# A change to a kernel

A Trainium2 kernel in raw Bass for eight cores. Each change is traced through the code before it is run; then its result is given, and at the end why.

## The inputs

From the reference program:

~~~python
kernel_name = 'mk_prb_d1_jaxref_1024_361a39'
def setup_inputs(seed: int = 0):
    np.random.seed(seed)
    _w = jnp.asarray
    def _L0_attn_setup():
        import jax, jax.numpy as jnp
        import numpy as np
        D_MODEL = 1024
        D_STATE = 128
        BATCH = 8
        SEQ = 4096
        key = jax.random.key(seed)
        ks = jax.random.split(key, 10)
        s = 0.1
        return {'x': jax.random.normal(ks[0], (BATCH, SEQ, D_MODEL), dtype=jnp.float32), 'Wi': jax.random.normal(ks[1], (D_STATE, D_MODEL), dtype=jnp.float32) * 0.02, 'bi': jnp.zeros((D_STATE,), dtype=jnp.float32), 'Ws': jax.random.normal(ks[2], (D_STATE, D_MODEL), dtype=jnp.float32) * 0.02, 'bs': jnp.zeros((D_STATE,), dtype=jnp.float32), 'Wo': jax.random.normal(ks[3], (D_MODEL, D_STATE), dtype=jnp.float32) * 0.02, 'bo': jnp.zeros((D_MODEL,), dtype=jnp.float32), 'A': jax.random.normal(ks[4], (D_STATE, D_STATE), dtype=jnp.float32) * s, 'B': jax.random.normal(ks[5], (D_STATE, D_STATE), dtype=jnp.float32) * s, 'C': jax.random.normal(ks[6], (D_STATE, D_STATE), dtype=jnp.float32) * s}
    _L0_attn_in = _L0_attn_setup()
    def _L0_ffn_setup():
        import jax, jax.numpy as jnp
        import numpy as np
        B, S, H, E, I, K = (2, 2048, 1024, 8, 1024, 2)
        ALPHA, LIMIT = (1.702, 7.0)
        key = jax.random.key(seed)
        ks = jax.random.split(key, 5)
        sc = 0.02
        return {'hidden_states': jax.random.normal(ks[0], (B, S, H), jnp.float32), 'router_weight': jax.random.normal(ks[1], (H, E), jnp.float32) * sc, 'gate_up_proj': jax.random.normal(ks[2], (E, H, 2 * I), jnp.float32) * sc, 'gate_up_proj_bias': jnp.zeros((E, 2 * I), jnp.float32), 'down_proj': jax.random.normal(ks[3], (E, I, H), jnp.float32) * sc, 'down_proj_bias': jnp.zeros((E, H), jnp.float32)}
    _L0_ffn_in = _L0_ffn_setup()
    _d = {
        "L0_attn_x": _L0_attn_in["x"],
        "L0_attn_Wi": _L0_attn_in["Wi"],
        "L0_attn_bi": _L0_attn_in["bi"],
        "L0_attn_Ws": _L0_attn_in["Ws"],
        "L0_attn_bs": _L0_attn_in["bs"],
        "L0_attn_Wo": _L0_attn_in["Wo"],
        "L0_attn_bo": _L0_attn_in["bo"],
        "L0_attn_A": _L0_attn_in["A"],
        "L0_attn_B": _L0_attn_in["B"],
        "L0_attn_C": _L0_attn_in["C"],
        "L0_ffn_router_weight": _L0_ffn_in["router_weight"],
        "L0_ffn_gate_up_proj": _L0_ffn_in["gate_up_proj"],
        "L0_ffn_gate_up_proj_bias": _L0_ffn_in["gate_up_proj_bias"],
        "L0_ffn_down_proj": _L0_ffn_in["down_proj"],
        "L0_ffn_down_proj_bias": _L0_ffn_in["down_proj_bias"],
    }
    _x0 = _d["L0_attn_x"]
    _d["L0_attn_x"] = jax.random.normal(jax.random.fold_in(jax.random.key(seed), 1), (2, 8192, 1024), dtype=_x0.dtype)
    del _x0
    return _d
~~~

## The kernel

This version passes the check below. Parts that the changes do not touch are left out, as marked.

~~~python
import numpy as np
import concourse.bass as bass
import concourse.mybir as mybir
from contextlib import ExitStack
from concourse.bass_utils import run_bass_kernel_spmd
F32 = mybir.dt.float32
BF16 = mybir.dt.bfloat16
I32 = mybir.dt.int32
U32 = mybir.dt.uint32
AX = mybir.AxisListType.X
ALU = mybir.AluOpType
ACT = mybir.ActivationFunctionType
DM = 1024
NTOK = 2048
W = 128
LCH = 32
NCH = NTOK // LCH
WCH = 96
WOFF = W - WCH
NSTEP = WCH + LCH
TW = W + NTOK
NDC = DM // 128
NT = NTOK // 128
NEXP = 8
NI = 1024
EPS = 1e-5
ALPHA = 1.702
LIMIT = 7.0
NB = 39
GR = 3
NG = NB // GR
NR = 3
GUS = 2 * NI * NDC
GH = GUS // 2
DNS = NI * NDC
BIG = 4096.0
UNITS = 9
PRE = (8, 4, 4, 4)
NPRE = sum(PRE)
YS_S = UNITS * (NG - 1) + 1
W11_S = YS_S + 4
TURNS = (0, 1, 2, 3, 4, 6, 5, 7, 8)
class Count:
    def __init__(self, engine):
        self.engine = engine
        self.values = {}
    def inc(self, ins, sem):
        self.values[sem.name] = self.values.get(sem.name, 0) + 1
        ins.then_inc(sem, 1)
        return sem, self.values[sem.name]
    def after(self, mark):
        self.engine.wait_ge(mark[0], mark[1])
def build_nc():
    nc = bass.Bass("TRN2", target_bir_lowering=False)
    def din(name, shape):
        return nc.dram_tensor(name, shape, F32, kind="ExternalInput").ap()
# ... lines 57 to 65 left out
    d_WoT = din("WoT", [128, DM])
# ... lines 67 to 72 left out
    d_rc = din("consts", [128, 192])
    d_W0 = din("W0", [NEXP * 128, GUS // 2])
    d_W1 = din("W1", [NEXP * 128, GUS // 2])
    d_Wd = din("Wd", [NEXP * 128, DNS])
    d_y = nc.dram_tensor("y", [NTOK, DM], F32, kind="ExternalOutput").ap()
    d_z = nc.dram_tensor("z", [NB * 128, DM], BF16, kind="Internal").ap()
    d_xn = nc.dram_tensor("xn", [NTOK, DM], BF16, kind="Internal").ap()
    d_gub = nc.dram_tensor("gub", [3, 128, 128], BF16, kind="Internal").ap()
    d_bo = nc.dram_tensor("bo3", [3, 128, 8], BF16, kind="Internal").ap()
    wgu_at = -(-nc.sbuf_base // 32) * 32
    wd_at = wgu_at + 2 * NR * GUS
    with ExitStack() as es:
        def sb(name, shape, dt):
            return es.enter_context(nc.sbuf_tensor(name, shape, dt))
        def ps(name, shape, dt):
            return es.enter_context(nc.psum_tensor(name, shape, dt))
        def sem(name):
            return es.enter_context(nc.semaphore(name))
        wgu = sb("wgu", [128, NR * GUS], BF16)
        wd = sb("wd", [128, NR * DNS], BF16)
        xg = sb("xg", [128, GR, DM], BF16)
        mix = sb("mix", [128, 13 * 512], BF16)
        actT = sb("actT", [128, GR, DM], BF16)
        zbuf = sb("zbuf", [128, 3, DM], BF16)
        SPb = sb("SPb", [128, 1 + TW], BF16)
        Dt = sb("Dt", [128, TW + LCH], BF16)
        G = sb("G", [128, NTOK], BF16)
# ... lines 100 to 105 left out
        sI32 = sb("sI32", [128, 128], F32)
        sWoT = sb("sWoT", [128, DM], BF16)
        sWr = sb("sWr", [128, NDC, 8], BF16)
        sbi = sb("sbi", [128, 1], F32)
        sbs = sb("sbs", [128, 1], F32)
        brow = sb("brow", [128, 2 * NI], BF16)
        sdm = sb("sdm", [128, 1], F32)
        bpart = sb("bpart", [128, 3, 136], BF16)
        stri = sb("stri", [128, 2, 128], BF16)
        ones = sb("ones", [128, 128], BF16)
        rc = sb("rc", [128, 192], F32)
        bn = sb("bn", [128, 4, 2, 6], F32)
        mv = sb("mv", [128, 4, 2], F32)
        sd = sb("sd", [128, 4, 2], F32)
        epst = sb("epst", [128, 1], F32)
        ohm = sb("ohm", [128, NT, 8], BF16)
        wtm = sb("wtm", [128, NT, 11], F32)
        vals = sb("vals", [128, 2, NT, 4], BF16)
        gidx = sb("gidx", [128, NB], U32)
        zidx = sb("zidx", [128, 2, NT], U32)
        wsl = sb("wsl", [128, NB], F32)
        rgt = sb("rgt", [128, 2, NB], U32)
        ohe = sb("ohe", [128, NB], BF16)
        lx0 = sb("lx0", [128, NG, NR], U32)
        lxd = sb("lxd", [128, NG, NR], U32)
        pgu = [ps("pg0", [128, 512], F32), ps("pu0", [128, 512], F32),
               ps("pg1", [128, 512], F32), ps("pu1", [128, 512], F32)]
        py = [ps("py0", [128, 512], F32), ps("py1", [128, 512], F32)]
        ptr = ps("ptr", [128, 1024], BF16)
        pch = ps("pch", [128, 512], F32)
        xln = wgu[:, GUS:3 * GUS].bitcast(F32)
        xwt = G[:].bitcast(F32)
        xfm = wd[:, DNS:2 * DNS].rearrange("p (t d f) -> p t d f", d=NDC, f=128)
        u_bf = wd[:, 2 * DNS:2 * DNS + TW]
        tmp = wd[:, 2 * DNS + TW:3 * DNS].bitcast(F32)
        tmpi = wd[:, 2 * DNS + TW:3 * DNS].bitcast(I32)
        def tm(lo, shape, of=tmp):
            n = 1
            for k in shape:
                n *= k
            names = "abc"[:len(shape)]
            flat = of[:, lo:lo + n]
            if len(shape) == 1:
                return flat
            return flat.rearrange("p (%s) -> p %s" % (" ".join(names), " ".join(names)),
                                  **{x: k for x, k in zip(names, shape)})
        r8 = [tm(128 * i, [NT, 8]) for i in range(3)]
# ... lines 153 to 158 left out
        sloti = tm(928, [2, NT], tmpi)
        ex8 = tm(960, [4, 16])
        cmpk = tm(1024, [8, 15])
        fj = tm(1152, [4, NB])
        ge = tm(1312, [NB, 9])
        li24 = tm(1664, [NB, 8])
        pm_sb = tm(1984, [2, NB, 2])
        gexp = tm(2144, [NG, 9])
        gev = tm(2272, [NG, 9])
        lis = tm(2400, [NG, NR])
        bsrc = tm(2144, [136])
        brest = tm(2304, [136])
        el_g = [mix[:, 512 * i:512 * (i + 1)] for i in range(2)]
        el_s = [mix[:, 512 * i:512 * (i + 1)] for i in range(2, 4)]
        el_u = [mix[:, 512 * i:512 * (i + 1)] for i in range(4, 7)]
        xT = mix[:, 3584:3584 + GR * DM].rearrange("p (i f) -> p i f", f=DM)
        ohp = mix[:, 0:4096].rearrange("p (k t f) -> p k t f", k=2, f=128)
        eqb = mix[:, 4096:4096 + 32 * NB].rearrange("p (i b) -> p i b", b=NB)
        rmap = wgu[:, 2 * GUS + GH:2 * GUS + GH + 32 * NB * 4].rearrange("p (w i b v) -> p w i b v", w=2, b=NB, v=2)
        sWiT = actT[:, 0].rearrange("p (d f) -> p d f", f=128)
        sWsT = actT[:, 1].rearrange("p (d f) -> p d f", f=128)
        sdbo = brow[0:11, 0:DM]
        sgub = brow[32:56, :]
        ys_bf = SPb[:, 0:NTOK]
        w11 = Dt[0:11, 0:NTOK]
        Dl = Dt[:, 0:TW].rearrange("p (l c) -> p l c", c=TW // LCH)
        pxt = [ptr[:], py[1][:].bitcast(BF16)]
        plog = pgu[3][:, 0:128].rearrange("p (t e) -> p t e", e=8)
        prank = py[0][:, 0:128].rearrange("p (t e) -> p t e", e=8)
        ptot = py[0][:, 128:256].rearrange("p (t e) -> p t e", e=8)
        pmap = pgu[2][:, 0:NB * 4].rearrange("p (w b v) -> p w b v", w=2, v=2)
        def XN(t):
            if t == NT:
                return xg[:, 0]
            return wgu[:, t * DM:(t + 1) * DM] if t < 8 else wd[:, (t - 8) * DM:(t - 7) * DM]
        def XR(t):
            at = (t // 4) * GUS + (t % 4) * 2 * DM if t < 12 else GH + (t - 12) * 2 * DM
            return wgu[:, at:at + 2 * DM].bitcast(F32)
        def ZR(t, k):
            at = (1 + t % 8 // 4) * GUS + GH + (t % 4 * 2 + k) * DM
            return wgu[:, at:at + DM]
        def X(t):
            return xwt if t == NT else xln[:, t * DM:(t + 1) * DM]
        s_eye = sem("s_eye")
        s_wr = sem("s_wr")
        s_proj = sem("s_proj")
        s_const = sem("s_const")
        s_late = sem("s_late")
        s_db = sem("s_db")
        s_x = [sem("s_x%d" % i) for i in range(NT + 1)]
        s_bsrc = sem("s_bsrc")
        s_bout = sem("s_bout")
        s_bias = sem("s_bias")
        s_xnd = [sem("s_xnd%d" % i) for i in range(2)]
        s_w0 = sem("s_w0")
        s_w1 = sem("s_w1")
        s_wd = sem("s_wd")
        s_l0 = sem("s_l0")
        s_l1 = sem("s_l1")
        s_ld = sem("s_ld")
        s_xg = [sem("s_xg%d" % i) for i in range(3)]
        s_z = [sem("s_z%d" % i) for i in range(3)]
        s_zr = [sem("s_zr%d" % i) for i in range(8)]
        s_y = sem("s_y")
        s_xp = sem("s_xp")
        s_xt = sem("s_xt")
        s_mu = sem("s_mu")
        s_ms = sem("s_ms")
        s_md = sem("s_md")
        s_log = sem("s_log")
        s_rank = sem("s_rank")
        s_map = sem("s_map")
        s_gu = sem("s_gu")
        s_ta = sem("s_ta")
        s_dn = sem("s_dn")
        s_tx = sem("s_tx")
        s_mstep = sem("s_mstep")
        s_mw = sem("s_mw")
        s_mys = sem("s_mys")
        s_cmb = sem("s_cmb")
        s_std = sem("s_std")
        s_xfm = sem("s_xfm")
        s_u = sem("s_u")
        s_sp = sem("s_sp")
        s_sigw = sem("s_sigw")
        s_ae = sem("s_ae")
        s_sig = sem("s_sig")
        s_yev = sem("s_yev")
        s_step = sem("s_step")
        s_w11 = sem("s_w11")
        s_ys = sem("s_ys")
        s_v = sem("s_v")
        s_init = sem("s_init")
        s_split = sem("s_split")
        s_var = sem("s_var")
        s_xn = sem("s_xn")
        s_rstd = sem("s_rstd")
        s_D = sem("s_D")
        s_dw = sem("s_dw")
        s_cnt = sem("s_cnt")
        s_ohp = sem("s_ohp")
        s_idx = sem("s_idx")
        s_tab = sem("s_tab")
        s_lx = sem("s_lx")
        s_wtm = sem("s_wtm")
        s_gate = sem("s_gate")
        s_up = sem("s_up")
        s_tw = sem("s_tw")
        s_act = sem("s_act")
        s_xT = sem("s_xT")
        s_state = sem("s_state")
        s_out = sem("s_out")
        block = es.enter_context(nc.Block())
        N_CONST = 7
        XND = 16 * NT // 2
        def normalised(e, t):
            e.wait_ge(s_xp if t % 2 else s_xn, t // 2 + 1)
        @block.gpsimd
        def _(g):
            last_token = g.to_reg(NTOK - 1)
            last_slot = g.to_reg(NB * 128 - 1)
            last_weight = g.to_reg(NEXP * 128 - 1)
            g.dma_start(sI16[:], d_eye).then_inc(s_eye, 16)
            g.dma_start(sWr[:], d_Wr).then_inc(s_wr, 16)
            for dst, src in [(sWiT, d_WiT), (sWsT, d_WsT), (sbi[:], d_bi), (sbs[:], d_bs)]:
                g.dma_start(dst, src).then_inc(s_proj, 16)
            for dst, src in [(sAT[:], d_AT), (sBT[:], d_BT), (sCT[:], d_CT), (sdm[:], d_dmask),
                             (stri[:], d_tri), (rc[:], d_rc), (sI32[:], d_eye)]:
                g.dma_start(dst, src).then_inc(s_const, 16)
            g.wait_ge(s_init, 6)
            g.dma_start(brow[0:8, 0:DM], d_dbr).then_inc(s_db, 16)
            for t in range(1, NT, 2):
                g.wait_ge(s_rstd, t // 2 + 1)
                g.tensor_scalar(XN(t), X(t), mv[:, t % 4, 0:1], sd[:, t % 4, 1:2],
                                ALU.subtract, ALU.mult).then_inc(s_xp, 1)
            g.wait_ge(s_x[NT], 16)
            g.wait_ge(s_xnd[0], XND)
            g.wait_ge(s_xt, NT // 2)
            g.dma_start(wgu[:, 0:GH], d_W0[0:128, :]).then_inc(s_w0, 16)
            g.dma_start(wgu[:, GH:GUS], d_W1[0:128, :]).then_inc(s_w1, 16)
            def gather(j):
                if j == 0:
                    g.wait_ge(s_idx, 2)
                    g.wait_ge(s_xt, NT + 1)
                    g.wait_ge(s_xnd[1], XND)
                if j >= GR:
                    g.wait_ge(s_tx, j - GR + 1)
                g.indirect_dma_start(out=xg[:, j % GR], out_offset=None, in_=d_xn,
                                     in_offset=bass.IndirectOffsetOnAxis(ap=gidx[:, j:j + 1], axis=0),
                                     bounds_check=last_token, oob_is_err=True).then_inc(s_xg[j % GR], 16)
            def load(dst, src, index, k, arrived):
                for place in range(1 if k == 0 else 0, NR):
                    g.indirect_dma_start(out=dst(place), out_offset=None, in_=src,
                                         in_offset=bass.IndirectOffsetOnAxis(ap=index[:, k, place:place + 1], axis=0),
                                         bounds_check=last_weight, oob_is_err=False).then_inc(arrived, 16)
            def load0(k):
                if k == 0:
                    g.wait_ge(s_lx, 1)
                    normalised(g, NT)
                    normalised(g, NT - 1)
                else:
                    g.wait_ge(s_gu, 6 * k - 3)
                load(lambda p: wgu[:, p * GUS:p * GUS + GH], d_W0, lx0, k, s_l0)
            def load1(k):
                if k > 0:
                    g.wait_ge(s_gu, 6 * k)
                load(lambda p: wgu[:, p * GUS + GH:(p + 1) * GUS], d_W1, lx0, k, s_l1)
            def loadd(k):
                if k == 0:
                    g.wait_ge(s_log, NT)
                    g.wait_ge(s_ms, 5)
                    g.wait_ge(s_md, 5)
                    g.wait_ge(s_lx, 2)
                    g.wait_ge(s_wtm, 1)
                else:
                    g.wait_ge(s_dn, 6 * k)
                load(lambda p: wd[:, p * DNS:(p + 1) * DNS], d_Wd, lxd, k, s_ld)
            for i in range(GR):
                gather(i)
            load0(0)
            load1(0)
            g.dma_start(wd[:, 0:DNS], d_Wd[0:128, :]).then_inc(s_wd, 16)
            g.dma_start(sWoT[:], d_WoT).then_inc(s_late, 16)
            loadd(0)
            for k in range(1, NG):
                for i in range(GR):
                    gather(GR * k + i)
                load0(k)
                load1(k)
                loadd(k)
            g.wait_ge(s_gu, 6 * NG)
            for i in range(3):
                g.wait_ge(s_z[i], 16 * NG)
            for i in range(NT):
                if i >= 8:
# ... lines 354 to 359 left out
        def _(s):
            s.dma_start(bsrc, d_bias).then_inc(s_bsrc, 16)
            for t in range(NT):
                s.dma_start(X(t), d_xm[t * 128:(t + 1) * 128, :]).then_inc(s_x[t], 16)
            s.dma_start(X(NT), d_xw[:, :]).then_inc(s_x[NT], 16)
            s.wait_ge(s_split, 3)
            for k in range(3):
                s.dma_start(d_gub[k], bpart[:, k, 0:128]).then_inc(s_bout, 16)
                s.dma_start(d_bo[k], bpart[:, k, 128:136]).then_inc(s_bout, 16)
            s.wait_ge(s_bout, 96)
            s.wait_ge(s_init, 6)
            s.dma_start(sgub, d_gub.rearrange("k (e c) f -> (k e) (c f)", e=8)).then_inc(s_bias, 16)
            s.dma_start(brow[8:11, 0:DM], d_bo.rearrange("k p f -> k (p f)")).then_inc(s_bias, 16)
            def z_out(b):
                s.wait_ge(s_yev, 2 * (b + 1))
                s.dma_start(d_z[b * 128:(b + 1) * 128, :], zbuf[:, b % 3]).then_inc(s_z[b % 3], 16)
            for b in range(NB - GR):
                z_out(b)
            for i in range(NT):
                if i == 0:
                    s.wait_ge(s_gu, 6 * NG - 3)
                if i == 12:
                    s.wait_ge(s_gu, 6 * NG)
                s.dma_start(XR(i), d_xm[i * 128:(i + 1) * 128, :]).then_inc(s_x[i], 16)
            for b in range(NB - GR, NB):
                z_out(b)
            for i in range(NT):
                s.wait_ge(s_out, 2 * (i + 1))
                s.dma_start(d_y[i * 128:(i + 1) * 128, :], XR(i)).then_inc(s_y, 16)
            s.wait_ge(s_y, 16 * NT)
        @block.tensor
        def _(t):
            lowered = t.get_value_cache()
            def load_offset(name, table, top):
                reg = t.alloc_register(name)
                t.reg_load(reg, table)
                return reg, t.snap(reg, donate=True, min_val=0, max_val=2 * top,
                                   guaranteed_mod_val=0, out_of_modulus=1024)
            def ring_matmul(out, lhs, tile, at, value, o, start, stop):
                rhs = tile[:, bass.ds((value + 2 * o) // 2, 512)]
                ins = t.matmul(out, lhs, rhs, start=start, stop=stop, skip_group_check=True)
                t.free_register(lowered.lower(rhs.offset * 2 + at))
                return ins
            def x_transposes(tc):
                normalised(t, tc)
                if tc < 2:
                    t.wait_ge(s_eye, 16)
                else:
                    t.wait_ge(s_xfm, tc - 1)
                for dc in range(NDC):
                    ins = t.transpose(pxt[tc % 2][:, dc * 128:(dc + 1) * 128],
                                      XN(tc)[:, dc * 128:(dc + 1) * 128], sI16[:])
                ins.then_inc(s_xt, 1)
            def logits(tc):
                t.wait_ge(s_xfm, tc + 1)
                if tc == 0:
                    t.wait_ge(s_wr, 16)
                for dc in range(NDC):
                    ins = t.matmul(plog[:, tc, :], xfm[:, tc % 8, dc, :], sWr[:, dc, :],
                                   start=(dc == 0), stop=(dc == NDC - 1), skip_group_check=True)
                ins.then_inc(s_log, 1)
# ... lines 421 to 487 left out
            def token_map(k):
                t.wait_ge(s_ohp, 2 + 2 * k)
                for i in range(k * NT, (k + 1) * NT):
                    ins = t.matmul(pmap[:, 0].rearrange("p b v -> p (b v)"), ohp[:, k, i % NT, :],
                                   rmap[:, 0, i].rearrange("p b v -> p (b v)"),
                                   start=(i == 0), stop=(i == 2 * NT - 1), skip_group_check=True)
                ins.then_inc(s_map, 1)
            def weight_map():
                t.wait_ge(s_ohp, 6)
                for i in range(2 * NT):
                    ins = t.matmul(pmap[:, 1].rearrange("p b v -> p (b v)"), ohp[:, i // NT, i % NT, :],
                                   rmap[:, 1, i].rearrange("p b v -> p (b v)"),
                                   start=(i == 0), stop=(i == 2 * NT - 1), skip_group_check=True)
                ins.then_inc(s_map, 1)
# ... lines 502 to 510 left out
            def bank_free(k, turn):
                if turn > 0 and TURNS[turn - 1] >= 6 and k == NG - 1:
                    turn -= 1
                if turn == 0:
                    t.wait_ge(s_xT, 3 * k + 3)
                elif TURNS[turn - 1] < 6:
                    t.wait_ge(s_ae, 6 * k + TURNS[turn - 1] + 1)
                else:
                    t.wait_ge(s_xT, 3 * (k + 1) + TURNS[turn - 1] - 5)
            def x_group(k, i):
                t.wait_ge(s_xg[i], 16 * (k + 1))
                if k > 0:
                    bank_free(k - 1, TURNS.index(6 + i))
                elif i == 0:
                    t.wait_ge(s_xfm, NT + 1)
                else:
                    t.wait_ge(s_xT, i)
                for q in range(NDC):
                    ins = t.transpose(ptr[:, q * 128:(q + 1) * 128], xg[:, i, q * 128:(q + 1) * 128], sI16[:])
                ins.then_inc(s_tx, 1)
            def act_group(k, u):
                bank_free(k, TURNS.index(u))
                t.wait_ge(s_act, 6 * k + u + 1)
                for q in range(4):
                    ins = t.transpose(ptr[:, q * 128:(q + 1) * 128],
                                      el_u[u % 3][:, q * 128:(q + 1) * 128], sI16[:])
                ins.then_inc(s_ta, 1)
# ... lines 538 to 560 left out
            def combine(n):
                i, h = divmod(n, 2)
                cols = slice(h * 512, (h + 1) * 512)
                if n == 0:
                    t.wait_ge(s_w11, 4)
                    t.wait_ge(s_ys, 4)
                    t.wait_ge(s_late, 16)
                    t.wait_ge(s_up, 6 * NG)
                if n >= 4:
                    t.wait_ge(s_out, n - 3)
# ... lines 571 to 580 left out
            def gate_up(k, u):
# ... lines 582 to 584 left out
                if k == 0:
                    if i == 0:
                        t.wait_ge(s_w1 if h else s_w0, 16)
                    elif i == 1:
                        t.wait_ge(s_l1 if h else s_l0, 32)
                elif i == 0:
                    t.wait_ge(s_l1 if h else s_l0, 16 * (2 + NR * k))
                if h == 0:
                    t.wait_ge(s_xT, j + 1)
# ... lines 594 to 617 left out
            def down(k, i):
                j = GR * k + i
                unit = 6 + i
                if k == 0:
                    if i == 0:
                        t.wait_ge(s_wd, 16)
                    elif i == 1:
                        t.wait_ge(s_ld, 32)
                elif i == 0:
                    t.wait_ge(s_ld, 16 * (2 + NR * k))
                reg, at = load_offset("dn%d" % j, rgt[0:1, 1, j:j + 1], (NR - 1) * DNS)
                for n in range(2):
                    if j > 0:
                        t.wait_ge(s_yev, 2 * j - 1 + n)
                    for ic in range(NDC):
# ... lines 633 to 636 left out
                        if ic == NDC - 1:
                            ins.then_inc(s_dn, 1)
                        if ic == 3 and n == 0:
                            background(k, unit)
                    if n == 0 and i < 2:
                        act_group(k, 4 + i)
                    elif n == (i < 2) and k + 1 < NG:
                        x_group(k + 1, i)
                t.free_register(reg)
# ... lines 646 to 648 left out
            t.wait_ge(s_db, 16)
            for k in range(NG):
                for u in range(6):
                    gate_up(k, u)
# ... lines 653 to 657 left out
        def _(v):
# ... lines 659 to 666 left out
            m_wtm = c.inc(v.memset(wtm[:], 1.0), s_v)
            c.inc(v.memset(ex8, 0.0), s_v)
            m = c.inc(v.memset(smask, 1.0), s_v)
            c.after(m)
            m_mask = c.inc(v.memset(smask[:, :, 0:1], 0.0), s_v)
            def moments(tc):
                b = tc % 4
                v.wait_ge(s_x[tc], 16)
                if tc >= 4:
                    normalised(v, tc - 4)
                c.inc(v.bn_stats(bn[:, b, 0], X(tc)[:, 0:512]), s_v)
                m = c.inc(v.bn_stats(bn[:, b, 1], X(tc)[:, 512:1024]), s_v)
                c.after(m)
                c.inc(v.bn_aggr(mv[:, b], bn[:, b].rearrange("p a s -> p (a s)")), s_var)
            def normalize(tc):
                b = tc % 4
                v.wait_ge(s_std, tc + 1)
                if tc % 2:
                    c.inc(v.reciprocal(sd[:, b, 1:2], sd[:, b, 0:1]), s_rstd)
                    return
                m = c.inc(v.reciprocal(sd[:, b, 1:2], sd[:, b, 0:1]), s_v)
                c.after(m)
                c.inc(v.tensor_scalar(XN(tc), X(tc), mv[:, b, 0:1], sd[:, b, 1:2],
                                      ALU.subtract, ALU.mult), s_xn)
            def split_biases():
                v.wait_ge(s_bsrc, 16)
                m = c.inc(v.tensor_copy(bpart[:, 0], bsrc), s_split)
                c.after(m)
                m = c.inc(v.tensor_sub(brest, bsrc, bpart[:, 0]), s_v)
                c.after(m)
                m = c.inc(v.tensor_copy(bpart[:, 1], brest), s_split)
                c.after(m)
                m = c.inc(v.tensor_sub(bsrc, brest, bpart[:, 1]), s_v)
                c.after(m)
                c.inc(v.tensor_copy(bpart[:, 2], bsrc), s_split)
            split_biases()
            for col in range(NT + 2):
                if col < NT + 1:
                    moments(col)
                if col >= 1:
                    normalize(col - 1)
            down8 = rc[:, 78:86].unsqueeze(1).to_broadcast([128, NT, 8])
            def bc8(a):
                return a.unsqueeze(2).to_broadcast([128, NT, 8])
            def one_hot(k, src, best):
                m = c.inc(v.reduce_max(m12[:, best], src, AX), s_v)
                c.after(m)
                m = c.inc(v.tensor_tensor(r8[1], src, bc8(m12[:, best]), ALU.is_equal), s_v)
                c.after(m)
                m = c.inc(v.tensor_mul(r8[2], r8[1], down8), s_v)
                c.after(m)
                m = c.inc(v.reduce_max(m12[:, 2], r8[2], AX), s_v)
                c.after(m)
                return c.inc(v.tensor_tensor(oh[:, k], r8[2], bc8(m12[:, 2]), ALU.is_equal), s_v)
            v.wait_ge(s_const, 16 * N_CONST)
            v.wait_ge(s_log, NT)
            m = one_hot(0, plog, 0)
            c.after(m)
            m = c.inc(v.scalar_tensor_tensor(r8[0], oh[:, 0], -1e30, plog, ALU.mult, ALU.add), s_v)
            c.after(m)
            m = one_hot(1, r8[0], 1)
# ... lines 728 to 752 left out
            first = ex8[:, 2, 2:10]
            m_first = c.inc(v.tensor_sub(first, ex8[:, 3, 0:8], ex8[:, 1, 0:8]), s_v)
            c.after(m_first)
            m = c.inc(v.scalar_tensor_tensor(r8[1], first.unsqueeze(1).to_broadcast([128, NT, 8]), 128.0,
                                             r8[2], ALU.mult, ALU.add), s_v)
            c.after(m)
            m = c.inc(v.tensor_add(r8[0], r8[1], prank), s_v)
# ... lines 760 to 775 left out
            m = c.inc(v.tensor_sub(slot, slot, slotp), s_v)
            c.inc(v.tensor_copy(vals[:, :, :, 0], rc[:, 158:159].unsqueeze(2).to_broadcast([128, 2, NT])), s_v)
            mw = c.inc(v.tensor_copy(vals[:, :, :, 1], rc[:, 161:177].unsqueeze(1).to_broadcast([128, 2, NT])), s_v)
            c.after(m)
            slot32 = slot.rearrange("p k t -> p (k t)")
            m = c.inc(v.tensor_tensor(eqb, rc[:, 39:78].unsqueeze(1).to_broadcast([128, 32, NB]),
                                      slot32.unsqueeze(2).to_broadcast([128, 32, NB]), ALU.is_equal), s_v)
            c.after(m)
# ... lines 784 to 787 left out
                                      ALU.is_equal), s_ohp)
                sl = slice(k * NT, (k + 1) * NT)
                c.inc(v.tensor_mul(rmap[:, 0, sl], eqb[:, sl].unsqueeze(3).to_broadcast([128, NT, NB, 2]),
                                   vals[:, k, :, 0:2].unsqueeze(2).to_broadcast([128, NT, NB, 2])), s_ohp)
            v.wait_ge(s_sigw, 1)
            mw = c.inc(v.tensor_scalar(wk[:, 1], wk[:, 0], -1.0, 1.0, ALU.mult, ALU.add), s_v)
            c.after(mw)
            mw = c.inc(v.tensor_copy(vals[:, :, :, 2], wk), s_v)
            c.after(mw)
            mw = c.inc(v.tensor_sub(vals[:, :, :, 3], wk, vals[:, :, :, 2]), s_v)
            grp = ex8[:, 0, 0:8]
            old = ex8[:, 3, 0:8]
            sooner = ex8[:, 0, 8:16]
            many = tm(1664, [8, 13])
            m = c.inc(v.tensor_tensor(many, first.unsqueeze(2).to_broadcast([128, 8, 13]),
                                      rc[:, 135:148].unsqueeze(1).to_broadcast([128, 8, 13]), ALU.is_ge), s_v)
            c.after(m)
            m = c.inc(v.reduce_sum(grp, many, AX), s_v)
            c.after(m)
            m = c.inc(v.tensor_tensor(many, ex8[:, 2, 0:8].unsqueeze(2).to_broadcast([128, 8, 13]),
                                      rc[:, 134:147].unsqueeze(1).to_broadcast([128, 8, 13]), ALU.is_gt), s_v)
            c.after(m)
            m_old = c.inc(v.reduce_sum(old, many, AX), s_v)
            v.wait_ge(s_map, 2)
            m = c.inc(v.tensor_copy(pm_sb[:, 0], pmap[:, 0]), s_v)
            c.after(m)
            m = c.inc(v.scalar_tensor_tensor(fj[:, 3], pm_sb[:, 0, :, 1], 128.0, pm_sb[:, 0, :, 0],
                                             ALU.mult, ALU.add), s_v)
            c.after(m)
            c.inc(v.tensor_scalar(gidx[:], fj[:, 3], -1.0, 0.0, ALU.add, ALU.max), s_idx)
            c.after(mw)
            for k in range(2):
                sl = slice(k * NT, (k + 1) * NT)
                c.inc(v.tensor_mul(rmap[:, 1, sl], eqb[:, sl].unsqueeze(3).to_broadcast([128, NT, NB, 2]),
                                   vals[:, k, :, 2:4].unsqueeze(2).to_broadcast([128, NT, NB, 2])), s_ohp)
            iob = rc[:, 0:39]
            m = c.inc(v.tensor_tensor(ge[:, :, 0:8], iob.unsqueeze(2).to_broadcast([128, NB, 8]),
                                      first.unsqueeze(1).to_broadcast([128, NB, 8]), ALU.is_ge), s_v)
# ... lines 826 to 828 left out
            c.after(m_ohe)
            c.inc(v.tensor_scalar(ohe[32:56], fj[32:56, 0], rc[32:56, 160:161], None, ALU.is_equal), s_tab)
            m = c.inc(v.tensor_scalar(fj[:, 1], fj[:, 0], 7.0, None, ALU.is_ge), s_v)
            c.after(m)
            m = c.inc(v.scalar_tensor_tensor(fj[:, 2], fj[:, 0], 4.0, fj[:, 1], ALU.is_ge, ALU.add), s_v)
            c.after(m)
            m = c.inc(v.scalar_tensor_tensor(fj[:, 1], fj[:, 2], -3.0, fj[:, 0], ALU.mult, ALU.add), s_v)
            c.after(m)
            c.inc(v.tensor_scalar(rgt[:, 0], fj[:, 1], -1.0, 2.0 * GUS, ALU.add, ALU.mult), s_tab)
            c.inc(v.tensor_scalar(rgt[:, 1], fj[:, 1], -1.0, 2.0 * DNS, ALU.add, ALU.mult), s_tab)
            def xt_out(k, i):
                v.wait_ge(s_tx, GR * k + i + 1)
                c.inc(v.tensor_copy(xT[:, i], ptr[:]), s_xT)
# ... lines 842 to 845 left out
            xt_out(0, 0)
            def load_index(dst, due):
                m = c.inc(v.tensor_tensor(ex8[:, 1, 0:8], due, old, ALU.max), s_v)
                c.after(m)
                m = c.inc(v.tensor_tensor(gexp, rc[:, 0:NG].unsqueeze(2).to_broadcast([128, NG, 9]),
                                          ex8[:, 1, 0:9].unsqueeze(1).to_broadcast([128, NG, 9]),
                                          ALU.is_equal), s_v)
                c.after(m)
                m = c.inc(v.tensor_mul(gev, gexp, rc[:, 125:134].unsqueeze(1).to_broadcast([128, NG, 9])), s_v)
                c.after(m)
                m = c.inc(v.reduce_sum(lis, gev.rearrange("p b (q s) -> p b s q", s=NR), AX), s_v)
                c.after(m)
                return c.inc(v.tensor_scalar(dst, lis, BIG, None, ALU.add), s_lx)
            c.after(m_old)
            m = c.inc(v.tensor_tensor(sooner, grp, rc[:, 148:156], ALU.subtract), s_v)
            c.after(m)
            m_lx = load_index(lx0[:], sooner)
            xt_out(0, 1)
            def late_tables():
                c.after(m_lx)
                load_index(lxd[:], grp)
                c.after(m_wtm)
                c.inc(v.tensor_mul(r8[0], oh[:, 0], bc8(wk[:, 0])), s_v)
                m = c.inc(v.tensor_mul(r8[1], oh[:, 1], bc8(wk[:, 1])), s_v)
                c.after(m)
                c.inc(v.tensor_add(wtm[:, :, 0:8], r8[0], r8[1]), s_wtm)
            def elementwise(n):
                gt, sg, ut = el_g[n % 2], el_s[n % 2], el_u[n % 3]
                v.wait_ge(s_gu, n + 1)
                if n >= 2:
                    v.wait_ge(s_act, n - 1)
                c.inc(v.tensor_scalar(gt, pgu[2 * (n % 2)][:], LIMIT, None, ALU.min), s_gate)
                if n >= 3:
# ... lines 879 to 883 left out
                c.after(m)
                c.inc(v.scalar_tensor_tensor(ut, ut, 1.0, sg, ALU.add, ALU.mult), s_act)
            for k in range(NG):
                if k == NG - 1:
                    v.wait_ge(s_step, NSTEP)
                    for q in range(4):
# ... lines 890 to 892 left out
                for u in range(6):
                    elementwise(6 * k + u)
                    if k == 0 and u == 0:
                        xt_out(0, 2)
                    elif k == 0 and u == 1:
                        late_tables()
                if k + 1 < NG:
                    for i in range(GR):
                        xt_out(k + 1, i)
            for n in range(2 * NT):
# ... lines 903 to 905 left out
                if h == 0:
                    v.wait_ge(s_x[i], 32)
                c.inc(v.tensor_add(XR(i)[:, cols], pgu[n % 4][:], XR(i)[:, cols]), s_out)
        @block.scalar
        def _(a):
            c = Count(a)
            def std(tc):
                b = tc % 4
                a.wait_ge(s_var, tc + 1)
                if tc == 0:
                    a.wait_ge(s_init, 6)
                if tc >= 4:
                    normalised(a, tc - 4)
                c.inc(a.activation(sd[:, b, 0:1], mv[:, b, 1:2], ACT.Sqrt, bias=epst[:]), s_std)
            def store_xn(tc):
                normalised(a, tc)
                a.dma_start(d_xn[tc * 128:(tc + 1) * 128, :], XN(tc)).then_inc(s_xnd[tc // 8], 16)
            def feature_major(tc):
                a.wait_ge(s_xt, tc + 1)
                if tc >= 8:
                    a.wait_ge(s_log, tc - 7)
                    a.wait_ge(s_ms, tc // 4 - 1)
                c.inc(a.copy(xfm[:, tc % 8], pxt[tc % 2]), s_xfm)
            def u_and_sp(q):
                n = 512 if q < 4 else 128
                c0 = W + 512 * q if q < 4 else 0
                a.wait_ge(s_mu, q + 1)
                c.inc(a.activation(u_bf[:, c0:c0 + n], pgu[0][:, 0:n], ACT.Identity, bias=sbi[:]), s_u)
                a.wait_ge(s_ms, q + 1)
                c.inc(a.activation(SPb[:, 1 + c0:1 + c0 + n], pgu[1][:, 0:n], ACT.Identity, bias=sbs[:]), s_sp)
            for col in range(NT + 3):
                if col < NT + 1:
                    std(col)
                if 1 <= col < NT + 1:
                    store_xn(col - 1)
                if 1 <= col < NT + 2:
                    feature_major(col - 1)
                if col >= 6 and (col - 6) % 4 == 0 and col < NT + 3:
                    u_and_sp((col - 6) // 4)
            u_and_sp(4)
            a.wait_ge(s_dw, 1)
            c.inc(a.activation(wk[:, 0], m12[:, 3], ACT.Sigmoid), s_sigw)
            for q in range(5):
                n = 512 if q < 4 else 128
                c0 = W + 512 * q if q < 4 else 0
                bank = pgu[2 - 2 * (q % 2)]
                a.wait_ge(s_md, q + 1)
                if q < 4:
                    c.inc(a.copy(Dl[:, :, c0 // LCH:(c0 + n) // LCH],
                                 bank[:, 0:n].rearrange("p (c l) -> p l c", l=LCH)), s_D)
                else:
                    c.inc(a.activation(Dl[:, :, 0:n // LCH], bank[:, 0:n].rearrange("p (c l) -> p l c", l=LCH),
                                       ACT.Copy, scale=sdm[:, 0:1]), s_D)
            def chain(n):
                a.wait_ge(s_mstep, n + 1)
                if n < WCH:
                    dst = gw[:, (n % 2) * NCH:(n % 2) * NCH + NCH]
                else:
                    dst = G[:, n - WCH:NTOK:LCH]
                c.inc(a.activation(dst, pch[:, (n % 8) * NCH:(n % 8 + 1) * NCH], ACT.Tanh), s_step)
            for n in range(NPRE):
                chain(n)
            def background(k, unit):
                n = UNITS * k + unit
                if NPRE + n < NSTEP:
                    chain(NPRE + n)
                elif YS_S <= n < W11_S:
                    q = n - YS_S
                    a.wait_ge(s_mys, q + 1)
                    c.inc(a.copy(ys_bf[:, q * 512:(q + 1) * 512], pch[:]), s_ys)
                elif W11_S <= n:
                    q = n - W11_S
                    a.wait_ge(s_mw, q + 1)
                    c.inc(a.copy(w11[:, q * 512:(q + 1) * 512], pch[0:11, :]), s_w11)
            def act_out(k, u):
                i, h = u % GR, u // GR
                a.wait_ge(s_ta, 6 * k + u + 1)
                c.inc(a.copy(actT[:, i, h * 512:(h + 1) * 512], ptr[:, 0:512]), s_ae)
            def sigmoid(n):
                a.wait_ge(s_gate, n + 1)
                c.inc(a.activation(el_s[n % 2], el_g[n % 2], ACT.Sigmoid, scale=ALPHA), s_sig)
            def y_out(b, h):
                a.wait_ge(s_dn, 2 * b + h + 1)
                if b == 0:
                    a.wait_ge(s_idx, 3)
                if b >= 3 and h == 0:
                    a.wait_ge(s_z[b % 3], 16 * (b // 3))
                c.inc(a.activation(zbuf[:, b % 3, h * 512:(h + 1) * 512], py[h][:], ACT.Copy,
                                   scale=wsl[:, b:b + 1]), s_yev)
            for k in range(NG):
                for u in range(6):
                    if u == 0 and k > 0:
                        y_out(GR * k - 1, 1)
                    if u > 0:
# ... lines 1000 to 1003 left out
                for i in range(GR):
                    if i == 0:
                        sigmoid(6 * k + 5)
                    else:
                        y_out(GR * k + i - 1, 1)
                    background(k, 6 + i)
# ... lines 1010 to 1012 left out
            y_out(NB - 1, 1)
    return nc
def constants():
    rc = np.zeros((128, 192), np.float32)
    p = np.arange(128, dtype=np.float32)
    rc[:, 0:39] = np.arange(39)
    rc[:, 39:78] = 128 * np.arange(39)
    rc[:, 78:86] = 8 - np.arange(8)
    rc[:, 86:94] = 1
    rc[:, 94:109] = 128 * np.arange(1, 16)
    for m in range(1, NEXP):
        rc[:, 125 + m] = m * 128 + p - BIG
    rc[:, 134:148] = GR * np.arange(14)
    rc[:, 151:156] = 1
    rc[:, 158] = p + 1
    rc[:, 160] = p % 8 + 1
    rc[:, 161:177] = np.arange(16)
    return rc
def prep_inputs(L0_attn_x, L0_attn_Wi, L0_attn_bi, L0_attn_Ws, L0_attn_bs,
                L0_attn_Wo, L0_attn_bo, L0_attn_A, L0_attn_B, L0_attn_C,
                L0_ffn_router_weight, L0_ffn_gate_up_proj, L0_ffn_gate_up_proj_bias,
                L0_ffn_down_proj, L0_ffn_down_proj_bias):
    f = lambda a: np.ascontiguousarray(np.asarray(a), dtype=np.float32)
    x = f(L0_attn_x).reshape(16384, DM)
    Wi, Ws, Wo = f(L0_attn_Wi), f(L0_attn_Ws), f(L0_attn_Wo)
    A, B, C = f(L0_attn_A), f(L0_attn_B), f(L0_attn_C)
# ... lines 1039 to 1054 left out
    for h in range(2):
        com["W%d" % h] = np.ascontiguousarray(gu[:, :, :, :, h]).reshape(NEXP * 128, GUS // 2)
    com["Wd"] = np.ascontiguousarray(dwn.reshape(NEXP, NDC, 128, DM).transpose(0, 2, 1, 3)).reshape(NEXP * 128, DNS)
    gb = np.concatenate([gub[:, 0::2], gub[:, 1::2]], axis=1)
    com["bias"] = np.concatenate([gb.reshape(128, 128), bo.reshape(128, 8)], axis=1)
    com["dbr"] = np.ascontiguousarray(dwb)
    tri = np.zeros((128, 2, 128), np.float32)
# ... lines 1062 to 1066 left out
    for c in range(8):
# ... lines 1068 to 1070 left out
        if c % 4 == 0:
            m["xw"] = np.zeros((W, DM), np.float32)
            m["dmask"] = np.zeros((128, 1), np.float32)
        else:
# ... lines 1075 to 1079 left out
def kernel(**inputs):
    in_maps = prep_inputs(**inputs)
    if "nc" not in _cache:
        _cache["nc"] = build_nc()
    res = run_bass_kernel_spmd(_cache["nc"], in_maps, core_ids=list(range(8)))
    out = np.concatenate([np.asarray(res.results[c]["y"]) for c in range(8)], axis=0)
    return out.reshape(2, 8192, DM)
~~~

## The check

Each version is built for the chip and then run in the instruction-level simulator with its race detector on. The run must end, and the outputs must be finite and agree with the reference within bounds. A version can fail by a data race, a semaphore race, a deadlock, NaN or inf, wrong values, a read of memory that it has not written, or a refusal by the build. The simulator fills memory that was never written with NaN and refuses most reads of bytes that still belong to an earlier tile.

## Change 1, to the kernel above

~~~diff
--- before.py
+++ after.py
@@ -116,7 +116,7 @@
         rc = sb("rc", [128, 192], F32)
         bn = sb("bn", [128, 4, 2, 6], F32)
         mv = sb("mv", [128, 4, 2], F32)
-        sd = sb("sd", [128, 4, 2], F32)
+        sd = sb("sd", [128, 4, 3], F32)
         epst = sb("epst", [128, 1], F32)
         ohm = sb("ohm", [128, NT, 8], BF16)
         wtm = sb("wtm", [128, NT, 11], F32)
@@ -127,7 +127,6 @@
         rgt = sb("rgt", [128, 2, NB], U32)
         ohe = sb("ohe", [128, NB], BF16)
         lx0 = sb("lx0", [128, NG, NR], U32)
-        lxd = sb("lxd", [128, NG, NR], U32)
         pgu = [ps("pg0", [128, 512], F32), ps("pu0", [128, 512], F32),
                ps("pg1", [128, 512], F32), ps("pu1", [128, 512], F32)]
         py = [ps("py0", [128, 512], F32), ps("py1", [128, 512], F32)]
@@ -188,9 +187,9 @@
         ptot = py[0][:, 128:256].rearrange("p (t e) -> p t e", e=8)
         pmap = pgu[2][:, 0:NB * 4].rearrange("p (w b v) -> p w b v", w=2, v=2)
         def XN(t):
-            if t == NT:
-                return xg[:, 0]
-            return wgu[:, t * DM:(t + 1) * DM] if t < 8 else wd[:, (t - 8) * DM:(t - 7) * DM]
+            if t == NT or t == 0:
+                return xg[:, 0] if t == NT else xg[:, 1]
+            return wgu[:, GUS + (t - 1) * DM:GUS + t * DM]
         def XR(t):
             at = (t // 4) * GUS + (t % 4) * 2 * DM if t < 12 else GH + (t - 12) * 2 * DM
             return wgu[:, at:at + 2 * DM].bitcast(F32)
@@ -220,7 +219,6 @@
         s_z = [sem("s_z%d" % i) for i in range(3)]
         s_zr = [sem("s_zr%d" % i) for i in range(8)]
         s_y = sem("s_y")
-        s_xp = sem("s_xp")
         s_xt = sem("s_xt")
         s_mu = sem("s_mu")
         s_ms = sem("s_ms")
@@ -237,6 +235,7 @@
         s_mys = sem("s_mys")
         s_cmb = sem("s_cmb")
         s_std = sem("s_std")
+        s_xna = sem("s_xna")
         s_xfm = sem("s_xfm")
         s_u = sem("s_u")
         s_sp = sem("s_sp")
@@ -252,7 +251,7 @@
         s_split = sem("s_split")
         s_var = sem("s_var")
         s_xn = sem("s_xn")
-        s_rstd = sem("s_rstd")
+        s_shift = sem("s_shift")
         s_D = sem("s_D")
         s_dw = sem("s_dw")
         s_cnt = sem("s_cnt")
@@ -272,7 +271,7 @@
         N_CONST = 7
         XND = 16 * NT // 2
         def normalised(e, t):
-            e.wait_ge(s_xp if t % 2 else s_xn, t // 2 + 1)
+            e.wait_ge(s_xna if t % 2 else s_xn, t // 2 + 1)
         @block.gpsimd
         def _(g):
             last_token = g.to_reg(NTOK - 1)
@@ -287,19 +286,18 @@
                 g.dma_start(dst, src).then_inc(s_const, 16)
             g.wait_ge(s_init, 6)
             g.dma_start(brow[0:8, 0:DM], d_dbr).then_inc(s_db, 16)
-            for t in range(1, NT, 2):
-                g.wait_ge(s_rstd, t // 2 + 1)
-                g.tensor_scalar(XN(t), X(t), mv[:, t % 4, 0:1], sd[:, t % 4, 1:2],
-                                ALU.subtract, ALU.mult).then_inc(s_xp, 1)
+            g.wait_ge(s_x[8], 16)
+            g.dma_start(wgu[:, 0:GH], d_W0[0:128, :]).then_inc(s_w0, 16)
+            g.wait_ge(s_x[12], 16)
+            g.dma_start(wgu[:, GH:GUS], d_W1[0:128, :]).then_inc(s_w1, 16)
             g.wait_ge(s_x[NT], 16)
-            g.wait_ge(s_xnd[0], XND)
-            g.wait_ge(s_xt, NT // 2)
-            g.dma_start(wgu[:, 0:GH], d_W0[0:128, :]).then_inc(s_w0, 16)
-            g.dma_start(wgu[:, GH:GUS], d_W1[0:128, :]).then_inc(s_w1, 16)
+            g.dma_start(wd[:, 0:DNS], d_Wd[0:128, :]).then_inc(s_wd, 16)
+            g.dma_start(sWoT[:], d_WoT).then_inc(s_late, 16)
             def gather(j):
                 if j == 0:
                     g.wait_ge(s_idx, 2)
                     g.wait_ge(s_xt, NT + 1)
+                    g.wait_ge(s_xnd[0], XND)
                     g.wait_ge(s_xnd[1], XND)
                 if j >= GR:
                     g.wait_ge(s_tx, j - GR + 1)
@@ -328,17 +326,14 @@
                     g.wait_ge(s_log, NT)
                     g.wait_ge(s_ms, 5)
                     g.wait_ge(s_md, 5)
-                    g.wait_ge(s_lx, 2)
                     g.wait_ge(s_wtm, 1)
                 else:
                     g.wait_ge(s_dn, 6 * k)
-                load(lambda p: wd[:, p * DNS:(p + 1) * DNS], d_Wd, lxd, k, s_ld)
+                load(lambda p: wd[:, p * DNS:(p + 1) * DNS], d_Wd, lx0, k, s_ld)
             for i in range(GR):
                 gather(i)
             load0(0)
             load1(0)
-            g.dma_start(wd[:, 0:DNS], d_Wd[0:128, :]).then_inc(s_wd, 16)
-            g.dma_start(sWoT[:], d_WoT).then_inc(s_late, 16)
             loadd(0)
             for k in range(1, NG):
                 for i in range(GR):
@@ -681,13 +676,16 @@
             def normalize(tc):
                 b = tc % 4
                 v.wait_ge(s_std, tc + 1)
+                m = c.inc(v.reciprocal(sd[:, b, 1:2], sd[:, b, 0:1]), s_v)
+                c.after(m)
                 if tc % 2:
-                    c.inc(v.reciprocal(sd[:, b, 1:2], sd[:, b, 0:1]), s_rstd)
-                    return
-                m = c.inc(v.reciprocal(sd[:, b, 1:2], sd[:, b, 0:1]), s_v)
-                c.after(m)
-                c.inc(v.tensor_scalar(XN(tc), X(tc), mv[:, b, 0:1], sd[:, b, 1:2],
-                                      ALU.subtract, ALU.mult), s_xn)
+                    c.inc(v.scalar_tensor_tensor(sd[:, b, 2:3], mv[:, b, 0:1], -1.0, sd[:, b, 1:2],
+                                                 ALU.mult, ALU.mult), s_shift)
+                else:
+                    if 0 < tc < NT:
+                        normalised(v, (tc - 1) // 2)
+                    c.inc(v.tensor_scalar(XN(tc), X(tc), mv[:, b, 0:1], sd[:, b, 1:2],
+                                          ALU.subtract, ALU.mult), s_xn)
             def split_biases():
                 v.wait_ge(s_bsrc, 16)
                 m = c.inc(v.tensor_copy(bpart[:, 0], bsrc), s_split)
@@ -797,7 +795,6 @@
             mw = c.inc(v.tensor_sub(vals[:, :, :, 3], wk, vals[:, :, :, 2]), s_v)
             grp = ex8[:, 0, 0:8]
             old = ex8[:, 3, 0:8]
-            sooner = ex8[:, 0, 8:16]
             many = tm(1664, [8, 13])
             m = c.inc(v.tensor_tensor(many, first.unsqueeze(2).to_broadcast([128, 8, 13]),
                                       rc[:, 135:148].unsqueeze(1).to_broadcast([128, 8, 13]), ALU.is_ge), s_v)
@@ -857,13 +854,9 @@
                 c.after(m)
                 return c.inc(v.tensor_scalar(dst, lis, BIG, None, ALU.add), s_lx)
             c.after(m_old)
-            m = c.inc(v.tensor_tensor(sooner, grp, rc[:, 148:156], ALU.subtract), s_v)
-            c.after(m)
-            m_lx = load_index(lx0[:], sooner)
+            m_lx = load_index(lx0[:], grp)
             xt_out(0, 1)
             def late_tables():
-                c.after(m_lx)
-                load_index(lxd[:], grp)
                 c.after(m_wtm)
                 c.inc(v.tensor_mul(r8[0], oh[:, 0], bc8(wk[:, 0])), s_v)
                 m = c.inc(v.tensor_mul(r8[1], oh[:, 1], bc8(wk[:, 1])), s_v)
@@ -917,6 +910,11 @@
                 if tc >= 4:
                     normalised(a, tc - 4)
                 c.inc(a.activation(sd[:, b, 0:1], mv[:, b, 1:2], ACT.Sqrt, bias=epst[:]), s_std)
+            def normalize(tc):
+                b = tc % 4
+                a.wait_ge(s_shift, tc // 2 + 1)
+                normalised(a, (tc - 1) // 2)
+                c.inc(a.activation(XN(tc), X(tc), ACT.Identity, bias=sd[:, b, 2:3], scale=sd[:, b, 1:2]), s_xna)
             def store_xn(tc):
                 normalised(a, tc)
                 a.dma_start(d_xn[tc * 128:(tc + 1) * 128, :], XN(tc)).then_inc(s_xnd[tc // 8], 16)
@@ -937,6 +935,8 @@
                 if col < NT + 1:
                     std(col)
                 if 1 <= col < NT + 1:
+                    if col % 2 == 0:
+                        normalize(col - 1)
                     store_xn(col - 1)
                 if 1 <= col < NT + 2:
                     feature_major(col - 1)
@@ -1023,7 +1023,6 @@
     for m in range(1, NEXP):
         rc[:, 125 + m] = m * 128 + p - BIG
     rc[:, 134:148] = GR * np.arange(14)
-    rc[:, 151:156] = 1
     rc[:, 158] = p + 1
     rc[:, 160] = p % 8 + 1
     rc[:, 161:177] = np.arange(16)
~~~

### Trace

1. The hunks, in order.
- `sd` grows from [128,4,2] to [128,4,3]; `lxd` is dropped.
- `XN`: tile 0 in `xg[:, 1]`, tile 16 in `xg[:, 0]`, tiles 1..15 in `wgu[:, GUS+(t-1)*DM : GUS+t*DM]`.
- Semaphores: `s_xp` and `s_rstd` go, `s_xna` and `s_shift` come; `normalised` uses `s_xna` for odd tiles.
- Pool queue: the odd normalisations go; W0, W1, Wd and WoT loads come earlier; `gather(0)` gains the `s_xnd[0]` wait; `loadd` loses `s_lx >= 2` and indexes with `lx0`.
- Vector `normalize`: odd tiles make a shift; even tiles wait before writing.
- `sooner`, the second `load_index` and its `c.after(m_lx)` go; `lx0` comes from `grp`.
- Scalar gains `normalize`, called at even `col`.
- `rc[:, 151:156] = 1` goes.

2. Footprint. `sd` gains 16 bytes per partition and `lxd` frees 13*3*4 = 156. Semaphores stay equal in number. `wgu` is allocated first, so `wgu_at` is unmoved.

3. Does the new `XN` destroy input tiles? `X(t)` covers `wgu` elements GUS+2048t to GUS+2048(t+1). `XN(1)` covers GUS+0..1023, in X(0); `XN(2)` the other half of X(0); `XN(8)` GUS+7168..8191, in X(3); `XN(15)` GUS+14336..15359, in X(7). In general `XN(t)` lies in X((t-1)//2), which is what both writers wait on: `normalised(v, (tc - 1) // 2)` and `normalised(a, (tc - 1) // 2)`. For tc=1 that is `s_xn >= 1`; tc=4 gives tile 1, `s_xna >= 1`; tc=15 gives tile 7, `s_xna >= 4`. Tile k's `bn_stats` precede its statistics, hence its normalisation. No t has t = (t-1)//2, so no instruction overlaps its own input. Tile 0 goes to `xg`, where no wait is needed.

4. Scalar's operands. Vector runs the reciprocal, waits on it through `c.after(m)`, then writes `sd[:, b, 2:3]` = mean * -1 * rstd and raises `s_shift`. Scalar waits `tc // 2 + 1`: 1 for tc=1, 4 for tc=7, 8 for tc=15, matching the number of odd tiles. The Trainium skill gives ACTIVATE as func(scale * in + bias) with per-partition [128,1] operands, so Identity yields x*rstd - mean*rstd. All operands are SBUF, the input fp32 and the output bf16. The tile's DMA arrival is carried by the vector's `s_x[tc]` wait through variance, std and shift.

5. Slot reuse in `mv` and `sd`, modulo 4. `moments(5)` waits `normalised(v, 1)`, which is `s_xna >= 1`, raised after scalar read `sd[:, 1, 1:3]` and after the shift read `mv`. `std(5)` has the same wait, and reciprocal(5) follows `s_std >= 6`. Column 2 is thereby protected too.

6. Could the three engines lock? Vector at col runs moments(col), then normalize(col-1). Scalar at col runs std(col), normalize(col-1) if col is even, the store, then feature_major(col-1). Tile 1: std(1) at scalar col 1, shift at vector col 2, activation at scalar col 2 after std(2), which needs only moments(2). Vector col 5 needs `s_xna >= 1`, from scalar col 2. Vector col 9 needs `normalised(5)`, from scalar col 6, ahead of `u_and_sp(0)`. The last odd tile, 15, comes at scalar col 16.

7. The tensor queue's prelude order is partly left out. Odd tile t was formerly available once std(t) ran at scalar col t; now it comes at col t+1. What sits between is store and feature_major(t-1) at col t; `u_and_sp` falls only on cols 6, 10, 14 and after, all even. feature_major(8) at col 9 waits `s_log >= 1` and `s_ms >= 1`; the latter was already waited on at col 6 in `u_and_sp(0)`. A lock would need tensor to put transposes(9) ahead of logits(0), a lag of nine tiles, which no printed line shows. This closes on the printed lines, with a small remainder.

8. Early weight loads. Place 0, `wgu[:, 0:GUS]`, no longer holds an XN tile, and X begins at GUS. `wd[:, 0:DNS]` formerly held XN(8..15); `xfm` starts at DNS and `u_bf` and `tmp` at 2*DNS, so it is free. `sWoT` is its own tensor. Are the waits on `s_x[8]` and `s_x[12]` ambiguous with the second increment of those semaphores? Those later DMAs wait `s_gu >= 6 * NG - 3`, which depends on `s_w0` and `s_w1`, issued after the Pool waits. They are ordered.

9. `gather(1)` overwrites `xg[:, 1]`, XN(0). Its readers are transposes(0), covered by `s_xt >= 17`, and its store, covered by the added `s_xnd[0] >= 128` (8 stores of 16). Gather 0 overwrites XN(16), also under `s_xt >= 17`. All `d_xn` rows have landed under both `s_xnd` waits, consistent with the skill's rule that only a completion semaphore orders dependent DMAs.

10. `load0(0)` and `load1(0)` overwrite XN(1..15) in place 1 and X in places 1 and 2. XN readers are closed by the gather waits earlier on the same queue; X readers by `normalised(g, 16)` (`s_xn >= 9`) and `normalised(g, 15)` (`s_xna >= 8`). `rmap` overlays X(12..14), and vector writes it after `s_log >= 16`, which follows transposes(15) and so scalar's reads of X(13).

11. Load indices. `rc[135:148]` is 3,6,...,39, so `grp` = floor(first/3), the group holding the expert's first block. `old` = ceil of the end of expert e-3, over 3, the first group in which its place is free. The former `sooner` loaded experts 3..7 one group early. With `grp`, load0(k) lands before group k, since gate_up at i == 0 waits `16 * (2 + NR * k)`: 80 for k=1, 608 for k=12. That is the schedule Wd had under `lxd`, so contents agree and `lx0` equals the old `lxd`. Later loads only delay tensor.

12. Removed waits. `load_index(lx0[:], grp)` follows `c.after(m)` for `grp` and `c.after(m_old)`. `loadd(0)` reads `lx0` after `s_lx >= 1` in `load0(0)`; only one increment exists now and no printed wait asks for two. It overwrites `tmp`: `load_index` scratch is finished under `s_lx`, and the r8 products under `s_wtm >= 1`. `gexp` and `gev` are no longer reused. `rc[:, 148:156]` has no other printed reader.

13. Weighing: no certain fault is found. The riskiest new access is scalar or vector writing XN(t) over X((t-1)//2), closed by `normalised(..., (tc - 1) // 2)`. The residual doubt is the unprinted tensor order against scalar's later odd tiles. The forecast is a pass.

Verdict before the run: it passes the check (chance of passing: 86 in 100).

### Result

The version passed the check. It also gave the right result on a Trainium2 chip.

## Why change 1 passed

A near version failed with a data race:

~~~text
RaceCondition: Single-core race (core 0)
WRITE(wgu) without proper synchronization with prior op READ(wgu) that updates s_xnd1 to 96, but this WRITE only waited on s_xnd1 >= 0. The prior op is SDMA packets on HWDGE queue of Activation (qActDynamicHW) engines 0,1,2,3,4,5,6,7,8,9,10,11,12,13,14,15 (#13 on engine 0).
Prior Instruction I-10026 : ACT DMACopy out=[dt.bfloat16@xn_set+1703936:[[1024, 128], [1, 1024]]] in=[dt.bfloat16@wgu_set+40960:[[49152, 128], [1, 1024]]] queue=qActDynamicHW mode=Copy oob_is_err=True cce_op=AluOpType.bypass single_packet=False ant_dge_precooked=True  update:S[s_xnd1]+=16
[cut]
~~~

From that version to this one:

~~~diff
--- before.py
+++ after.py
@@ -190,5 +190,5 @@
             if t == NT or t == 0:
                 return xg[:, 0] if t == NT else xg[:, 1]
-            return wgu[:, GUS + 2 * (t - 1) * DM:GUS + (2 * t - 1) * DM]
+            return wgu[:, GUS + (t - 1) * DM:GUS + t * DM]
         def XR(t):
             at = (t // 4) * GUS + (t % 4) * 2 * DM if t < 12 else GH + (t - 12) * 2 * DM
@@ -683,6 +683,6 @@
                                                  ALU.mult, ALU.mult), s_shift)
                 else:
-                    if tc > 0 and tc < NT:
-                        normalised(v, tc - 1)
+                    if 0 < tc < NT:
+                        normalised(v, (tc - 1) // 2)
                     c.inc(v.tensor_scalar(XN(tc), X(tc), mv[:, b, 0:1], sd[:, b, 1:2],
                                           ALU.subtract, ALU.mult), s_xn)
@@ -914,5 +914,5 @@
                 b = tc % 4
                 a.wait_ge(s_shift, tc // 2 + 1)
-                normalised(a, tc - 1)
+                normalised(a, (tc - 1) // 2)
                 c.inc(a.activation(XN(tc), X(tc), ACT.Identity, bias=sd[:, b, 2:3], scale=sd[:, b, 1:2]), s_xna)
             def store_xn(tc):
~~~

The easiest place to break was where the normalised tiles sit in `wgu`. `return wgu[:, GUS + (t - 1) * DM:GUS + t * DM]` puts tiles 1 to 15 in elements 16384 to 31743. `rmap` begins at `2 * GUS + GH` = 40960 and ends before 45952, so no `store_xn` source meets it.

The near version used `GUS + 2 * (t - 1) * DM`, which puts tile 13 at 40960, the first element of `rmap`. The message names that store: its source is `wgu_set+40960`, its destination offset 1703936 is 13*128*1024, and 96 on `s_xnd1` is the sixth store of tiles 8 to 15.

The write is not named in the message. It is likely Vector's first `rmap` multiply, whose chain through `s_log` shows that the transposes are done but not that the store has read its source. The Pool gathers and reloads are out, since `gather(0)` waits `s_xnd[1]` to 128.

The rule comes from the message and the DMA page: another engine may rewrite a store's source only once it knows the store complete, which its full completion count shows. The packed layout also lays tile t over `X((t-1)//2)`, and `normalised(..., (tc - 1) // 2)` in both writers closes that. The near version's fate on a chip was not run.

The trace in hindsight. The forecast was right. Step 3 decided it by fixing the packed addresses and the matching wait; steps 9 and 10 close the gathers and reloads.

Step 10 puts `rmap` on X(12..14), correctly, but checks only scalar's reads of X(13). It never sets `rmap` against the asynchronous stores of the normalised tiles. The gap from 31744 to 40960 closes that, so step 13's choice of riskiest access misses the near version's fault.

Step 11 is too wide in "loaded experts 3..7 one group early": `load_index` took the maximum of `due` and `old`, so a load came early only where `old` allowed.

Step 7 rested on the left-out tensor order; the run settles that doubt, with no deadlock. Its list of what sits between leaves out `std(t+1)`, which also runs before the odd tile's activation; step 6 has it.

Step 8 puts `tmp` at 2*DNS. Only `u_bf` starts there; `tmp` starts at `2 * DNS + TW`, and the conclusion that `wd[:, 0:DNS]` is free stands.

To carry over. When tiles that a DMA stores move into a shared buffer, compute their last address and check every later overlay of that range for a wait on the store's completion semaphore, because a wait on the compute readers does not cover the DMA's read.
